# A change to a kernel

A Trainium2 kernel in raw Bass. Each change is traced through the code before it is run; then its result is given, and at the end why.

## The inputs

From the reference program:

~~~python
kernel_name = 'mk_xattn_seq_d1_seqx_r4_59fe81'
~~~

The reference program's inputs, by name, type and shape:

~~~text
x: float32 [2, 1024, 256]
ctx_1024: float32 [2, 77, 256]
L0_xattn_Wq_s: float32 [16, 256, 16]
L0_xattn_bq_s: float32 [16, 16]
L0_xattn_Wk_s: float32 [16, 256, 16]
L0_xattn_bk_s: float32 [16, 16]
L0_xattn_Wv_s: float32 [16, 256, 16]
L0_xattn_bv_s: float32 [16, 16]
L0_xattn_W1: float32 [256, 256]
L0_xattn_b1: float32 [256]
L0_xattn_g1: float32 [256]
L0_xattn_be1: float32 [256]
L0_xattn_Wq_c: float32 [16, 256, 16]
L0_xattn_bq_c: float32 [16, 16]
L0_xattn_Wk_c: float32 [16, 256, 16]
L0_xattn_bk_c: float32 [16, 16]
L0_xattn_Wv_c: float32 [16, 256, 16]
L0_xattn_bv_c: float32 [16, 16]
L0_xattn_W2: float32 [256, 256]
L0_xattn_b2: float32 [256]
L0_xattn_g2: float32 [256]
L0_xattn_be2: float32 [256]
L0_xattn_g3: float32 [256]
L0_xattn_be3: float32 [256]
L0_xattn_Wf1: float32 [256, 1024]
L0_xattn_bf1: float32 [1024]
L0_xattn_Wf2: float32 [1024, 256]
L0_xattn_bf2: float32 [256]
~~~

## The kernel

This version passes the check below. Parts that the changes do not touch are left out, as marked.

~~~python
from contextlib import ExitStack
import concourse.bass as bass
from concourse import mybir
ALU = mybir.AluOpType
ACT = mybir.ActivationFunctionType
AX = mybir.AxisListType
F32 = mybir.dt.float32
F32R = mybir.dt.float32r
BF16 = mybir.dt.bfloat16
P = 128
B, T, C, H, D = 2, 1024, 256, 16, 16
S_CTX = 77
# ... lines 13 to 17 left out
CHUNK = 512
CT = CHUNK // P
NCH = B * T // CHUNK
TILES = T // P
GH = 4
NG = B * H // GH
GW = GH * D
PARTS = 3
QP = [0, 0, 0, 1, 1, 2]
KP = [0, 1, 2, 0, 1, 0]
ROWS = D * len(QP)
Q_RUNS = [(0, 0, 3), (3, 1, 2), (5, 2, 1)]
K_RUNS = [(0, 0, 3), (3, 0, 2), (5, 0, 1)]
ROWS_S = ROWS + PARTS
SCALE = float(D) ** 0.5
NEG = -1e30
BANK = 512
# ... lines 35 to 37 left out
BQ_S, BK_S, BQ_C, BK_C, G1, BE1, G2, BE2, G3, BE3, BF1 = 0, 2, 4, 6, 8, 10, 12, 14, 16, 18, 20
# ... lines 39 to 41 left out
class Attention:
    def __init__(self, causal, keys, slots, before):
        self.causal, self.keys, self.slots = causal, keys, slots
        self.nb = len(slots)
# ... lines 46 to 48 left out
        for tiles in ([[0], [1], [2], [3], [4, 5], [6, 7]] if causal else [[0]]):
            off, pieces = 0, []
            for i in tiles:
                w = T - i * P if causal else T
                pieces.append((i, T - w, w, off))
                off += w
            self.steps.append((pieces, off))
        self.n_steps = len(self.steps)
        if causal:
            self.units = [(ui, h, k) for ui, (_, width) in enumerate(self.steps)
                          for h in range(GH) for k in range(-(-width // BANK))]
        else:
            self.units = [(0, h, k) for k in range(T // BANK) for h in range(GH)]
        self.pieces, self.product_at = [], {}
        if causal:
            for ui, (tiles, _) in enumerate(self.steps):
                self.pieces.append((ui, [(n, bank) for n, tile in enumerate(tiles)
                                         for bank in range(tile[1] // BANK, 2)]))
                to = (ui + 1) % self.n_steps
                self.product_at[self.first_unit(to + 1) - 1] = (ui + 1 == self.n_steps, ui)
# ... lines 69 to 71 left out
        self.n_copies = 1 if causal else 2
        self.chunks = []
        for t in range(TILES):
            keys_t = (t + 1) * P if causal else keys
            for s in range(0, keys_t, BANK):
                w = min(BANK, keys_t - s)
                nh = min(BANK // w, GH)
                self.chunks += [(t, h, nh, s, w) for h in range(0, GH, nh)]
        self.late_chunk = [c[0] >= CT for c in self.chunks].index(True) if causal else 0
# ... lines 81 to 83 left out
        self.before = before
# ... lines 85 to 96 left out
    def probs_slot(self, g, ui):
        return (self.n_steps * g + ui + (not self.causal)) % P_SLOTS
# ... lines 99 to 107 left out
    def spread(self, costs):
# ... lines 109 to 113 left out
    def place(self, events, starts, length, chunk_starts, shifts):
        unit_at = self.spread([self.unit_width(u) + BANK for u in range(len(self.units))])
        chunk_at = self.spread([nh * w + 64 for _, _, nh, _, w in self.chunks])
        for g in range(NG):
            for c in range(len(self.chunks)):
                events.append((chunk_starts[g] + length * chunk_at[c], 0, ("chunk", self, g, c)))
            events.append((shifts[g], 0, ("shift", self, g)))
            for u in range(len(self.units)):
                t = starts[g] + length * unit_at[u]
                events.append((t, 1, ("score", self, g, u)))
                if u in self.product_at:
                    lag, n = self.product_at[u]
                    if g >= lag:
# ... lines 127 to 132 stand in the diff
SELF_EARLY = [14, 18, 22, 26, 30, 36, 44]
def order():
    events = []
    starts = [g * SELF_US for g in range(NG)]
    SELF.place(events, starts, SELF_US, [t - 1.35 * SELF_US for t in starts], [t - 0.23 * SELF_US for t in starts])
    crossed = [END + t for t in (0.0, 6.5, 13.5, 20.1, 58.0, 64.5, 74.0, 80.5)]
    leads = [17.0, 17.0, 15.0, 13.0, 13.0, 14.0, 16.5, 17.0]
    CROSS.place(events, crossed, CROSS_US, [t - a for t, a in zip(crossed, leads)],
                [t - a + CROSS_US + 1.8 for t, a in zip(crossed, leads)])
    def add(t, *what):
        events.append((t, 3, what))
    add(END + 2.9, "product", SELF, NG - 1, SELF.n_pieces - 1)
    for g in range(NG):
        after = starts[g + 1] if g + 1 < NG else END
        add(after + (5.4 if g + 1 < NG else 3.2), "copy", SELF, g, 0)
        add(after + (5.5 if g + 1 < NG else 4.6), "packed", SELF, g)
        if g % 2:
            at = after + (10.1 if g + 1 < NG else 8.0)
            add(at, "inverted", SELF, g)
            add(at + 0.1, "stored", SELF, g)
            add(at + 0.1, "spread", SELF, g)
            add(at + 8.8, "divided", SELF, g)
    for g in range(NG):
        nxt = crossed[g] + CROSS_US
        add(nxt - 0.07 * CROSS_US, "product", CROSS, g, 0)
        if g + 1 < NG:
            add(nxt + 0.45 * CROSS_US, "product", CROSS, g, 1)
# ... lines 160 to 176 stand in the diff
    add(crossed[-1] + CROSS_US - 0.2, "inverted", CROSS, NG - 3)
    for n, t in enumerate([5.2 * SELF_US, 5.8 * SELF_US, END + 17.0, END + 17.1]):
        for half in range(2):
            add(t + (1.5 if n < 2 else 0.05) * half, "rows", SELF, n, half)
        add((t + 6.0, t + 6.0, END + 18.0, END + 19.0)[n], "norm", SELF, n)
    for n, t in enumerate([6.25 * SELF_US, 6.6 * SELF_US, END + 21.0, END + 23.0]):
        for kc in range(KC):
            add(t + 0.4 * kc, "turn", SELF, n, kc)
        for hh in range(2):
            add(t + 3.0 + 1.0 * hh, "qproj", SELF, n, hh)
            add(t + 5.0 + 1.0 * hh, "second", SELF, n, hh)
# ... lines 188 to 196 stand in the diff
            add(w2 + 3.0 * n + 1.5 * half, "rows", CROSS, n, half)
        add(w2 + 8.0 + 3.0 * n, "norm", CROSS, n)
    add(END + 32.2, "weights", SELF, 0)
    add(END + 75.0, "raw", SELF, 0)
    events.sort(key=lambda e: e[:2])
    stream = [what for _, _, what in events] + [("product", CROSS, NG - 1, 1)]
    uses = [what for what in stream if what[0] in USES]
    count, kept = 0, []
    for what in stream:
        if what[0] in USES:
# ... lines 207 to 214 left out
    return sum(what[0] != "turn" for what in RING[:use + 1])
ACT_NORMS = [0, 1, 2, 3, 2 * NCH, 2 * NCH + 1]
def at_least(eng, sem, value):
    if not isinstance(value, int) or value > 0:
        eng.wait_ge(sem, value)
def build(nc, x, w_qkv, w_ctx, w_mid, w_f1, w_f2, ctx_t, cols, rows, out):
    x_d = x.rearrange("b t c -> (b t) c").rearrange("(n p) c -> p n c", p=P)
    out_d = out.rearrange("b t c -> (b t) c").rearrange("(n p) c -> p n c", p=P)
    q_dram = nc.dram_tensor("q_parts", (PARTS, NG, GW, T), BF16).ap()
# ... lines 224 to 229 stand in the diff
            return ctx.enter_context(nc.sbuf_tensor(name, shape, dt))
        def sem(name):
            return ctx.enter_context(nc.semaphore(name))
        xs = sb("xs", [P, NCH * CT, C])
        wmid = sb("wmid", [P, KC, 3 * C])
        col = sb("col", [P, NCOLS])
        row = sb("row", [P, 5, C])
# ... lines 237 to 239 left out
        neghalf = sb("neghalf", [P, CT])
        arena_h = sb("arena_h", [P, NG // 2 * T])
        heads_out = arena_h[:, :].rearrange("p (g t) -> p g t", g=NG // 2)
        recips = sb("recips", [P, T])
        sums = sb("sums", [P, 2 * GH * T // P])
# ... lines 245 to 247 left out
        ctxt = arena_h[:, n_qkv + n_ctx:n_qkv + n_ctx + KC * B * S_CTX].rearrange("p (k n) -> p k n", k=KC)
        with ExitStack() as self_only:
            arena_v = self_only.enter_context(nc.sbuf_tensor("arena_v", [P, NG * TILES * GW], F32))
# ... lines 251 to 255 left out
        v_ctx = sb("v_ctx", [S_CTX, NG, GW])
        with ExitStack() as between:
            xn_mid = between.enter_context(nc.sbuf_tensor("xn_mid", [P, 2, KC, CHUNK], F32))
        wf1_high = sb("wf1_high", [P, KC, FF], F32R)
        wf1r = (wf1_high[:, :, :], wf1_low[:, :, :])
        v_group = sb("v_group", [P, 2, TILES, GH, 32])
        out_t = sb("out_t", [P, 2, T])
        max_a = sb("max_a", [P, 2, GH, TILES])
        max_b = sb("max_b", [P, 2, GH, 4])
        neg_m = sb("neg_m", [P, GH * TILES])
        neg_r = sb("neg_r", [P, GH * TILES])
        shift = sb("shift", [P, PARTS, GH * TILES], BF16)
        shift_t = sb("shift_t", [PARTS * GH * TILES, P], BF16)
        parts = sb("parts", [P, 4, PARTS, CHUNK], BF16)
        stats = sb("stats", [P, CT, 6])
        mean_var = sb("mean_var", [P, 2, CT, 2])
        veps = sb("veps", [P, 2, CT])
        rstd = sb("rstd", [P, 2, CT])
        neg_mean = sb("neg_mean", [P, 2, CT])
        xn = sb("xn", [P, 2, CT, C])
        with ExitStack() as attention_only:
# ... lines 277 to 282 stand in the diff
        probs = arena_p[:, :].rearrange("p (s h t) -> p s h t", s=P_SLOTS, h=GH)
        wf2r = sb("wf2r", [P, 2, FF // P, C], F32R)
        hid_r = sb("hid_r", [P, 2, FF // P, CHUNK], F32R)
        xn_r = sb("xn_r", [P, 2, 2, KC, CHUNK], F32R)
        sb("scratch_place", [P, 4 * 1024])
        wqkv_r = sb("wqkv_r", [P, 2, KC, 3 * C], F32R)
        at = [4 * 1024]
        def scratch(*shape):
# ... lines 291 to 298 left out
            return a.rearrange("p (" + " ".join(names) + ") -> p " + " ".join(names),
                               **{k: s for k, s in zip(names, shape)})
        xn_t = scratch(2, KC, CHUNK)
        rest = scratch(4, CHUNK)
        full = rest[:, 0:2, :]
        rest_mid = arena_v[:, 0:4 * CHUNK].rearrange("p (a b) -> p a b", a=4)
        def normed_t(k, kc):
            return xn_mid[:, k % 2, kc, :] if NCH <= k < 2 * NCH else xn_t[:, k % 2, kc, :]
        ps = ctx.enter_context(nc.psum_tensor("ps", [P, 8, 512], F32))
        acc = ps[:, 6:8, :].rearrange("p b (j c) -> p (b j) c", c=C)
        out_region = ps[:, 6:8, :].rearrange("p b n -> p (b n)")
        def m_bank(use):
            return ps[:, S_BANKS + use % M_BANKS, :]
        x_in = [sem(f"x_in{n}") for n in range(NCH)]
        wqkv_in, col_in, row_in, ctx_in, mid_in, ff_in = (sem(n) for n in
            ("wqkv_in", "col_in", "row_in", "ctx_in", "mid_in", "ff_in"))
        consts = sem("consts")
        ln_stats, ln_var, ln_veps, ln_rstd, ln_done = (sem(n) for n in
            ("ln_stats", "ln_var", "ln_veps", "ln_rstd", "ln_done"))
        ln_neg, ln_pow = sem("ln_neg"), sem("ln_pow")
        bias_added = sem("bias_added")
        tp_full, tp_read = sem("tp_full"), sem("tp_read")
        ring_full = sem("ring_full")
# ... lines 322 to 327 stand in the diff
        xn_full, xn_low = sem("xn_full"), sem("xn_low")
        hid_full, hid_done, hid_low = sem("hid_full"), sem("hid_done"), sem("hid_low")
        out_done = sem("out_done")
        class Sems:
            def __init__(self, pre, a, first=None):
                s = lambda name: sem(f"{pre}_{name}")
                self.q_in = [s(f"q_in{p}") for p in range(a.nb)]
                self.k_in = s("k_in")
                self.shift_in = [s(f"shift_in{p}") for p in range(a.nb)]
# ... lines 337 to 344 left out
        S1, S2 = Sems("self", SELF), Sems("cross", CROSS)
        of = {SELF: S1, CROSS: S2}
        scores, exps, pv = sem("scores"), sem("exps"), sem("pv")
        use_full, use_read = sem("use_full"), sem("use_read")
        maxima, shift_step = sem("maxima"), sem("shift_step")
# ... lines 350 to 355 left out
        U_KC, U_QC, U_H = 4 * NCH, 4 * NCH + 2, 4 * NCH + 2 + 2 * NCH
        def split_unit(u):
            if u < U_KC:
                n, s = divmod(u, 4)
                dst, c0 = (k_dram, BK_S) if s % 2 else (q_dram, BQ_S)
                hh = s // 2
            elif u < U_QC:
                hh = u - U_KC
                d = [kc_dram[:, 4 * b + 2 * hh:4 * b + 2 * hh + 2, :, :] for b in range(B)]
                return B * S_CTX, BK_C + hh, [(a.rearrange("p g r t -> (g r) p t"), b * S_CTX, S_CTX)
# ... lines 366 to 371 stand in the diff
            return CHUNK, c0 + hh, [(a.rearrange("p g r t -> (g r) p t"), 0, CHUNK)]
        def parts_landed(u):
            return 16 * sum(2 if U_KC <= v < U_QC else 1 for v in range(u % 4, u + 1, 4))
        def rest_of(u, width):
            return (rest_mid if u >= U_QC else rest)[:, u % 4, 0:width]
        def qproj_use(u):
            return USE_AT["qproj", SELF, (u - U_QC) // 2, u % 2]
        def split_from(u, width):
            return m_bank(qproj_use(u))[:, 0:width] if u >= U_QC else ps[:, unit_bank(u), 0:width]
# ... lines 381 to 384 left out
        def pack_sums(eng, a, s, g):
# ... lines 386 to 389 left out
            r0 = GW * (g % 2)
            eng.dma_start(sums[r0:r0 + GW, :],
                          out_t[1::2 * D, g % 2, :].rearrange("h (s c) -> h s c", c=sums.shape[1]))\
                .then_inc(s.sums_in[g % 2], 16)
        def pack_heads(eng, a, s, g):
            eng.wait_ge(s.out_copied, a.n_copies * (g + 1))
            r0 = GW * (g % 2)
            eng.dma_start(heads_out[r0:r0 + GW, g // 2, :],
# ... lines 398 to 401 left out
        def _(sp):
            sp.dma_start(xs[:, 0:CT, :], x_d[:, 0:CT, :]).then_inc(x_in[0], 16)
            sp.dma_start(col[:, :], cols).then_inc(col_in, 16)
            sp.dma_start(wqkv[:, :, :], w_qkv.rearrange("(k p) n -> p k n", p=P)).then_inc(wqkv_in, 16)
            for n in range(1, NCH):
                sp.dma_start(xs[:, n * CT:(n + 1) * CT, :], x_d[:, n * CT:(n + 1) * CT, :]).then_inc(x_in[n], 16)
                if n == 1:
                    sp.dma_start(row[:, :, :], rows.rearrange("(o r) c -> o r c", o=1).to_broadcast([P, 5, C]))\
                        .then_inc(row_in, 16)
            sp.dma_start(wctx[:, :, :], w_ctx.rearrange("(k p) n -> p k n", p=P)).then_inc(ctx_in, 16)
            sp.dma_start(ctxt[:, :, :], ctx_t.rearrange("(k p) n -> p k n", p=P)).then_inc(ctx_in, 16)
            sp.dma_start(wmid[:, :, :], w_mid.rearrange("(k p) n -> p k n", p=P)).then_inc(mid_in, 16)
            def store_parts(u):
                width, _, dsts = split_unit(u)
                sp.wait_ge(split_p, u + 1)
                for dst, c0, w in dsts:
                    sp.dma_start(dst, parts[:, u % 4, :, c0:c0 + w]).then_inc(parts_out[u % 4], 16)
            def load_blocks(src, dst, which, gs, arrived, lo=0, hi=None, blks=range(len(QP))):
                for blk in blks:
                    r0, n = next((b * D + blk - b, n) for b, _, n in Q_RUNS if b <= blk < b + n)
                    sp.dma_start(dst[r0:r0 + (D - 1) * n + 1:n, :, lo:hi],
                                 src[which[blk], gs, :, lo:hi].rearrange("g (d h) t -> d g h t", d=D))\
                        .then_inc(arrived, 16)
            def load_half(half):
                lo, hi = half * CHUNK, (half + 1) * CHUNK
                arrived = S1.q_in[0] if half else half_in
                for slot in range(2):
                    sp.wait_ge(parts_out[slot], parts_landed(4 * half + slot))
                load_blocks(q_dram, q_stack[:, 0, :, :], QP, slice(0, 1), arrived, lo, hi)
                load_blocks(k_dram, k_self[:, 0, :, :], KP, slice(0, 1), arrived, lo, hi)
            def load_run(src, dst, g, arrived, blk, part, n, same):
# ... lines 433 to 439 stand in the diff
                        sp.wait_ge(scores, SELF.units_to(g - a.nb + 1))
                elif g < a.nb:
                    held = max(n for n in range(NG) if n % SELF.nb == slot % SELF.nb)
                    sp.wait_ge(scores, SELF.units_to(held + 1))
# ... lines 444 to 450 stand in the diff
                        load_run(k_dram, k_self[0:ROWS, slot, :, :], g, s.q_in[g % a.nb],
                                 *K_RUNS[n - len(Q_RUNS)], False)
            def load_shift(a, g, use):
                sp.wait_ge(use_read, dve_uses(use))
                for k in range(PARTS):
                    n = GH * TILES
                    dst = q_stack[ROWS + k:ROWS + k + 1, a.slots[g % a.nb], :, :]
                    sp.dma_start(dst.rearrange("o h (i t) -> o (h i) t", t=P), shift_t[k * n:(k + 1) * n, :])\
                        .then_inc(of[a].shift_in[g % a.nb], 16)
            def store_recips(a, g):
                s = of[a]
                sp.wait_ge(s.recips_done, g // 2 + 1)
                dst = recip_dram[0 if a.causal else 1, g // 2]
                sp.dma_start(dst.rearrange("h (s c) -> (h s) c", c=sums.shape[1]), sums[:, :])\
                    .then_inc(s.recips_stored, 16)
            def spread_recips(a, g):
                s = of[a]
                dst = recip_dram[0 if a.causal else 1, g // 2]
# ... lines 469 to 472 left out
                sp.dma_start(recips[:, :], dst.rearrange("h (o t) -> h o t", o=1).to_broadcast([2 * GH, D, T]))\
                    .then_inc(s.recips_in, 16)
            def self_loads(g, u):
# ... lines 476 to 478 left out
                if g and u < 2 * len(Q_RUNS):
                    if g - 1 + SELF.nb < NG:
                        load_stacks(SELF, g - 1 + SELF.nb, [u])
# ... lines 482 to 485 left out
            def attention():
                for op, a, *what in STREAM:
                    if op == "use" and what[1][0] == "shift":
                        load_shift(a, what[1][2], what[0])
                    elif op == "packed":
                        pack_sums(sp, a, of[a], *what)
                        pack_heads(sp, a, of[a], *what)
                    elif op == "stored":
                        store_recips(a, *what)
                    elif op == "spread":
                        spread_recips(a, *what)
                    elif op == "score" and a.causal:
                        self_loads(*what)
# ... lines 499 to 511 stand in the diff
                        sp.dma_start(wf2, w_f2.rearrange("(k p) n -> p k n", p=P)).then_inc(ff_in, 16)
                pack_sums(sp, CROSS, S2, NG - 2)
                pack_heads(sp, CROSS, S2, NG - 2)
                pack_heads(sp, CROSS, S2, NG - 1)
                store_recips(CROSS, NG - 1)
                spread_recips(CROSS, NG - 1)
            def wait_parts(units):
                for slot in range(4):
                    sp.wait_ge(parts_out[slot], parts_landed(max(u for u in range(units) if u % 4 == slot)))
            for u in range(U_QC):
                if u in (NCH, 2 * NCH):
                    load_half(u // NCH - 1)
                if u == 3 * NCH:
                    wait_parts(2 * NCH)
                    load_stacks(SELF, 1)
                store_parts(u)
            load_stacks(SELF, 2)
            wait_parts(U_QC)
            attention()
            for n in range(NCH):
                for half in range(2):
                    sp.wait_ge(acc_read, 2 * a_at["f", n] + half + 1)
                    t0 = n * CT + 2 * half
                    sp.dma_start(out_d[:, t0:t0 + 2, :], xs[:, t0:t0 + 2, :]).then_inc(out_done, 16)
            sp.wait_ge(out_done, 16 * 2 * NCH)
        @block.gpsimd
        def _(pool):
            c = [0]
            def made(ins, n=1):
                ins.then_inc(consts, 1)
# ... lines 542 to 552 left out
            def ln_root(k):
# ... lines 554 to 556 left out
                if k in ACT_NORMS:
                    pool.tensor_scalar(neg_mean[:, k % 2, :], mean_var[:, k % 2, :, 0], -1.0, None, ALU.mult)\
# ... lines 559 to 562 left out
                if k in ACT_NORMS:
                    pool.wait_ge(ln_pow, ACT_NORMS.index(k) + 1)
                    pool.wait_ge(ln_neg, ACT_NORMS.index(k) + 1)
                    pool.tensor_tensor(neg_mean[:, k % 2, :], neg_mean[:, k % 2, :], rstd[:, k % 2, :], ALU.mult)\
                        .then_inc(ln_rstd, 1)
            def add_bias(k):
                n = k % NCH
                r = (B1, B2, BF2)[k // NCH]
                pool.wait_ge(ln_done, CT * (k + 1))
                if k == 0:
                    pool.wait_ge(row_in, 16)
                for j in range(CT):
                    xt = xs[:, n * CT + j, :]
                    ins = pool.tensor_tensor(xt, xt, row[:, r, :], ALU.add)
                ins.then_inc(bias_added, 1)
            def third_parts(*units):
                for u in units:
                    width, _, _ = split_unit(u)
                    p = parts[:, u % 4, :, 0:width]
# ... lines 582 to 588 left out
            def set_v(g):
                pool.wait_ge(acc_read, 2 * a_at["v", 1 + 2 * (g // (NG // B))] + 2)
                if g > 1:
                    pool.wait_ge(pv, SELF.pieces_to(g - 1))
                pool.tensor_copy(v_group[:, g % 2, :, :, 0::2],
                                 v_self[:, g, :, :].rearrange("p i (h d) -> p i h d", d=D)).then_inc(S1.v_set, 1)
            def set_v_ctx():
                pool.wait_ge(acc_read, 2 * a_at["vc", 0] + 2)
                pool.wait_ge(pv, SELF.pieces_to(NG - 1))
                pool.wait_ge(S1.masked, SELF.kt * (NG - 1) + 1)
                pool.memset(v_group[64:P, 0, :, :, :], 0.0).then_inc(S2.v_set, 1)
                pool.wait_ge(S2.v_set, 1)
                pool.memset(v_group[0:S_CTX, 0, :, :, 1::2], 1.0).then_inc(S2.v_set, 1)
                pool.tensor_copy(v_group[0:S_CTX, 0, :, :, 0::2],
                                 v_ctx[:, :, :].rearrange("p g (h d) -> p g h d", d=D)).then_inc(S2.v_set, 1)
# ... lines 604 to 612 stand in the diff
                pool.tensor_tensor(neg_r[:, :], neg_m[:, :], shift[:, 0, :], ALU.subtract).then_inc(shift_step, 1)
                pool.wait_ge(shift_step, base + 3)
                pool.tensor_copy(shift[:, 1, :], neg_r[:, :]).then_inc(shift_step, 1)
                pool.wait_ge(shift_step, base + 4)
                pool.tensor_tensor(shift[:, 2, :], neg_r[:, :], shift[:, 1, :], ALU.subtract).then_inc(shift_step, 1)
            def mask(g, ui):
                pool.wait_ge(exps, SELF.units_to(g, ui + 1))
                for i, q0, w, off in SELF.steps[ui][0]:
                    blk = probs[:, SELF.probs_slot(g, ui), :, off:off + P]
                    pool.affine_select(out=blk, in_=blk, compare_op=ALU.is_ge, fill=0.0, base=0,
                                       pattern=[[0, GH], [1, P]], channel_multiplier=-1).then_inc(S1.masked, 1)
            def attention():
                set_v(0)
                for op, a, *what in STREAM:
                    if op == "use" and what[1][0] == "chunk" and what[1][3] + 1 == len(a.chunks):
                        split_shift(a, what[1][2])
                    elif op == "norm":
                        ln_root((NCH if a.causal else 2 * NCH) + what[0])
                    elif op == "bias":
                        add_bias(NCH + what[0])
                    elif op == "weights":
                        pool.wait_ge(ff_in, 16)
                        weight_halves(*wf1r, wf1, wf1_halves)
                    elif op == "second":
                        third_parts(U_QC + 2 * what[0] + what[1])
                    elif op == "score" and a.causal and a.step_end(*what) is not None:
# ... lines 639 to 666 left out
            made(pool.memset(k_self[ROWS:ROWS_S, :, :, :], 1.0))
            pool.wait_ge(consts, 9)
            third_parts(*range(12, U_QC))
            pool.wait_ge(acc_full, 2 * a_at["v", NCH - 1] + 2)
            pool.wait_ge(split_p, U_QC)
            made(pool.memset(probs[64:P, 2, :, SELF.steps[2][1]:T], 0.0))
            pool.wait_ge(consts, 10)
            attention()
            pool.wait_ge(pv, CROSS.pieces_to(NG))
# ... lines 676 to 684 left out
        def _(act):
            def copy_half(k, kc, bank):
# ... lines 687 to 693 left out
                if kc == 0 and 2 * NCH + 2 <= k:
                    act.wait_ge(ring_full, U_QC + 8 * (k - 2 * NCH - 2) + 8)
# ... lines 696 to 708 left out
            def first_part(u):
                width, c, _ = split_unit(u)
                if u < U_QC:
# ... lines 712 to 714 left out
                if u >= 4:
                    act.wait_ge(parts_out[u % 4], parts_landed(u - 4))
                nc.scalar.activation(parts[:, u % 4, 0, 0:width], split_from(u, width), ACT.Identity,
                                     bias=col[:, c:c + 1]).then_inc(split_a, 1)
            def second_part(u):
                width, _, _ = split_unit(u)
                if u < U_QC:
# ... lines 722 to 724 left out
                nc.scalar.activation(parts[:, u % 4, 1, 0:width], rest_of(u, width), ACT.Copy)\
                    .then_inc(split_b, 1)
            def split(units):
                first_part(units[0])
                for u, after in zip(units, units[1:]):
# ... lines 730 to 740 left out
            def copy_out(a, g, n):
# ... lines 742 to 749 left out
                w = T // a.n_copies
                nc.scalar.activation(out_t[:, g % 2, n * w:(n + 1) * w], out_region[:, n * w:(n + 1) * w],
                                     ACT.Copy).then_inc(s.out_copied, 1)
            def attention():
                for op, a, *what in STREAM:
                    if op == "score":
                        exp(a, *what)
                    elif op == "copy":
                        copy_out(a, *what)
                    elif op == "norm" and not a.causal and what[0] == 0:
                        apply_norm(2 * NCH)
                    elif op == "use" and what[1][0] == "turn":
                        copy_half(NCH + what[1][2], what[1][3], m_bank(what[0]))
                    elif op == "use" and what[1][0] == "qproj":
                        first_part(U_QC + 2 * what[1][2] + what[1][3])
                    elif op == "second":
                        second_part(U_QC + 2 * what[0] + what[1])
                copy_norm(2 * NCH)
                for n in range(CROSS.n_copies):
                    copy_out(CROSS, NG - 1, n)
                pack_sums(act, CROSS, S2, NG - 1)
            def apply_norm(k):
# ... lines 772 to 775 left out
                for j in range(CT):
                    nc.scalar.activation(xn[:, p, j, :], xs[:, k % NCH * CT + j, :], ACT.Identity,
# ... lines 778 to 790 left out
            split(range(4 * (NCH - 1), U_QC))
            act.wait_ge(split_p, U_QC)
# ... lines 793 to 812 left out
        def _(pe):
            def turn_norm(k):
                i, p = k, k % 2
                pe.wait_ge(ln_done, CT * (k + 1))
                for kc in range(KC):
                    at_least(pe, tp_read, 2 * (i - 1) + kc + 1)
                    for j in range(CT):
                        ins = nc.tensor.transpose(ps[:, kc, j * P:(j + 1) * P], xn[:, p, j, kc * P:(kc + 1) * P],
                                                  identf[:, :])
                    ins.then_inc(tp_full, 1)
            def ring_free(u):
                if u < U_KC:
# ... lines 825 to 827 left out
                    elif c == 3 or c == 0 and n:
                        pe.wait_ge(split_v, (u - 3 if c else u - 1) + 1)
                elif u < U_QC:
# ... lines 831 to 834 left out
                elif u - 4 >= U_H:
                    pe.wait_ge(hid_done, u - 4 - U_H + 1)
            def project(u, k, weights, rhs, width, n_terms=KC):
                ring_free(u)
                for t in range(n_terms):
                    ins = nc.tensor.matmul(ps[:, unit_bank(u), 0:width], weights(t), rhs(t),
                                           start=(t == 0), stop=(t == n_terms - 1))
                ins.then_inc(ring_full, 1)
            def rows_product(key, lhs_t, rhs, n_k):
                i = a_at[key]
                for half in range(2):
                    at_least(pe, acc_read, 2 * (i - 1) + half + 1)
                    if key[0] == "v":
                        pe.wait_ge(split_v, 4 * key[1] + 2 + half)
                    for j in (2 * half, 2 * half + 1):
                        for k in range(n_k):
                            ins = nc.tensor.matmul(acc[:, j, :], lhs_t(k, j), rhs(k), start=(k == 0),
                                                   stop=(k == n_k - 1))
                    ins.then_inc(acc_full, 1)
            def qkv(n):
# ... lines 855 to 859 left out
                for s in range(4):
                    c0 = (0, 2, 1, 3)[s] * P
                    project(4 * n + s, n, lambda t: wqkv_r[:, terms[t][1], terms[t][0], c0:c0 + P],
                            lambda t: xn_r[:, terms[t][2], p, terms[t][0], :], CHUNK, len(terms))
# ... lines 864 to 869 left out
            def context():
                pe.wait_ge(ctx_in, 32)
                for hh in range(2):
                    project(U_KC + hh, 0, lambda kc: wctx[:, kc, hh * P:(hh + 1) * P], lambda kc: ctxt[:, kc, :],
                            B * S_CTX)
                i = a_at["vc", 0]
                pe.wait_ge(acc_read, 2 * i)
                pe.wait_ge(split_v, U_QC)
                for b in range(B):
                    for kc in range(KC):
                        ins = nc.tensor.matmul(acc[0:S_CTX, 2 * b, :], ctxt[:, kc, b * S_CTX:(b + 1) * S_CTX],
                                               wctx[:, kc, C:2 * C], start=(kc == 0), stop=(kc == KC - 1))
                    ins.then_inc(acc_full, 1)
# ... lines 883 to 888 stand in the diff
                if c == 0 and g == 0 and a.causal:
                    pe.wait_ge(half_in, 16 * 2 * len(QP))
                elif c == (a.late_chunk if g == 0 else 0):
# ... lines 892 to 905 stand in the diff
                        ins = nc.tensor.matmul(m_bank(use)[:, o + w - P:o + w], identb[:, :], maskb[:, :],
                                               start=False, stop=True)
                return ins
            def shift_rows(use, a, g):
                pe.wait_ge(shift_step, 5 * (a.group0 + g + 1))
                dst = m_bank(use).bitcast(BF16)[0:PARTS * GH * TILES, 0:P]
                return nc.tensor.transpose(dst, shift[:, :, :].rearrange("p a b -> p (a b)"), identb[:, :])
            def rows(use, a, n, half):
                b, t0 = n // 2, n % 2 * CHUNK + 2 * half * P
                pe.wait_ge(of[a].heads_done, KC * (b + 1))
                if a.causal and n == 0:
                    pe.wait_ge(mid_in, 16)
                w0 = W1 if a.causal else W2
                for j in range(2):
                    for kc in range(KC):
                        ins = nc.tensor.matmul(m_bank(use)[:, j * C:(j + 1) * C],
                                               heads_out[:, KC * b + kc, t0 + j * P:t0 + (j + 1) * P],
                                               wmid[:, kc, w0:w0 + C], start=(kc == 0), stop=(kc == KC - 1))
                return ins
            def turn(use, n, kc):
                pe.wait_ge(ln_done, CT * (NCH + n + 1))
                for j in range(CT):
                    ins = nc.tensor.transpose(m_bank(use)[:, j * P:(j + 1) * P],
                                              xn[:, n % 2, j, kc * P:(kc + 1) * P], identf[:, :])
                return ins
            def qproj(use, n, hh):
                pe.wait_ge(tp_read, 2 * (NCH + n) + 2)
                for kc in range(KC):
                    ins = nc.tensor.matmul(m_bank(use), wmid[:, kc, WQ_C + hh * P:WQ_C + (hh + 1) * P],
                                           normed_t(NCH + n, kc), start=(kc == 0), stop=(kc == KC - 1))
                return ins
            def score(a, g, u):
                ui, h, k = a.units[u]
                unit = a.units_to(g) + u
                if u == 0:
                    pe.wait_ge(of[a].shift_in[g % a.nb], 16 * PARTS * (g // a.nb + 1))
                at_least(pe, exps, unit - S_BANKS + 1)
                for i, q0, w, off in a.steps[ui][0]:
                    lo, hi = max(off, k * BANK), min(off + w, (k + 1) * BANK)
# ... lines 945 to 951 stand in the diff
                ui, parts_of = a.pieces[n]
                tiles, s = a.steps[ui][0], of[a]
                if a.causal:
                    pe.wait_ge(s.masked, a.kt * g + tiles[-1][0] + 1)
                    if ui == 0:
                        pe.wait_ge(s.v_set, g + 1)
                        at_least(pe, s.out_copied, g)
                else:
                    pe.wait_ge(exps, a.units_to(g) + GH * (n + 1))
# ... lines 961 to 965 left out
                slot = a.probs_slot(g, ui)
                for m, bank in parts_of:
                    i, q0, w, off = tiles[m]
                    lo, hi = max(q0, BANK * bank), BANK * (bank + 1)
                    last = i == a.kt - 1 or a.causal and bank == 0 and i == 3
                    for h in range(GH):
                        v = v_group[:, g % 2, i, h, :] if a.causal else v_group[:, 0, g, h, :]
                        o = off + lo - q0
                        ins = nc.tensor.matmul(out_region[32 * h:32 * h + 32, lo:hi], v,
                                               probs[:, slot, h, o:o + hi - lo],
                                               start=(i == 0), stop=last, skip_group_check=True)
                ins.then_inc(pv, 1)
# ... lines 978 to 985 left out
            def attention(lo, hi=None):
                for op, a, *what in STREAM[lo:hi]:
                    if op == "score":
                        score(a, *what)
                    elif op == "product":
                        product(a, *what)
                    elif op == "use":
# ... lines 993 to 996 left out
                        elif kind == "shift":
                            shift_rows(use, a, *which).then_inc(use_full, 1)
                        elif kind == "rows":
                            rows(use, a, *which).then_inc(use_full, 1)
                        elif kind == "turn":
# ... lines 1002 to 1014 left out
            pe.wait_ge(split_v, U_QC)
# ... lines 1016 to 1018 left out
            pe.wait_ge(exps, CROSS.units_to(NG))
            def heads_product(k, s, w0):
                b, t0 = k % NCH // 2, k % 2 * CHUNK
                pe.wait_ge(s.heads_done, KC * (b + 1))
                rows_product(("w", k), lambda kc, j: heads_out[:, KC * b + kc, t0 + j * P:t0 + (j + 1) * P],
# ... lines 1024 to 1028 left out
            def feed_out(n):
                pe.wait_ge(hid_low, (FF // P) * (n + 1))
                if n == 0:
                    pe.wait_ge(wf2_halves, 2)
                    pe.wait_ge(S2.out_copied, CROSS.n_copies * NG)
# ... lines 1034 to 1036 left out
            def hidden(n):
                k = 2 * NCH + n
                pe.wait_ge(xn_low, KC * (n + 1))
                for f in range(FF // P):
# ... lines 1041 to 1043 left out
                    for i, (kc, hw, hx) in enumerate(terms):
                        ins = nc.tensor.matmul(ps[:, 2 + u % 4, :], wf1r[hw][:, kc, f * P:(f + 1) * P],
                                               xn_r[:, hx, k % 2, kc, :], start=(i == 0),
                                               stop=(i == len(terms) - 1))
                    ins.then_inc(ring_full, 1)
# ... lines 1049 to 1056 left out
        def _(dve):
            def ln_sums(k):
                n, p = k % NCH, k % 2
                at_least(dve, ln_var, k)
                at_least(dve, ln_done, CT * (k - 1))
                for j in range(CT):
                    nc.vector.bn_stats(stats[:, j, :], xs[:, n * CT + j, :]).then_inc(ln_stats, 1)
                dve.wait_ge(ln_stats, CT * (k + 1))
                for j in range(CT):
                    ins = nc.vector.bn_aggr(mean_var[:, p, j, :], stats[:, j, :])
                ins.then_inc(ln_var, 1)
            def ln_apply(k):
# ... lines 1069 to 1072 left out
                for j in range(CT):
                    nc.vector.tensor_scalar(xn[:, p, j, :], xs[:, n * CT + j, :], mean_var[:, p, j, 0:1],
                                            rstd[:, p, j:j + 1], ALU.subtract, ALU.mult).then_inc(ln_done, 1)
            def split(u):
# ... lines 1077 to 1079 left out
                nc.vector.scalar_tensor_tensor(rest_of(u, width), split_from(u, width), col[:, c:c + 1],
                                               parts[:, u % 4, 0, 0:width], ALU.add, ALU.subtract)\
                    .then_inc(split_v if u < U_QC else use_read, 1)
            def add_v(n):
                b, i0 = n // 2, (n % 2) * CT
                for half in range(2):
                    dve.wait_ge(acc_full, 2 * a_at["v", n] + half + 1)
                    for j in (2 * half, 2 * half + 1):
                        dst = v_self[:, 4 * b:4 * b + 4, i0 + j, :]
                        ins = nc.vector.tensor_tensor(dst, acc[:, j, :].rearrange("p (g c) -> p g c", g=4),
                                                      row[:, BV_S, :].rearrange("p (g c) -> p g c", g=4), ALU.add)
                    ins.then_inc(acc_read, 1)
            def add_half(bank, n, half):
                xt = xs[:, n * CT + 2 * half:n * CT + 2 * half + 2, :]
                return nc.vector.tensor_tensor(xt, bank, xt, ALU.add)
            def add_rows(key, n, bias_k):
                i = a_at[key]
                dve.wait_ge(bias_added, bias_k + 1)
                for half in range(2):
                    dve.wait_ge(acc_full, 2 * i + half + 1)
                    add_half(acc[:, 2 * half:2 * half + 2, :], n, half).then_inc(acc_read, 1)
                dve.wait_ge(acc_read, 2 * i + 2)
            def chunk(use, a, g, c):
                t, h0, nh, s0, w = a.chunks[c]
                n, p = a.group0 + g, g % 2
                if c == 0:
                    at_least(dve, shift_step, 5 * (n - 2) + 1)
                    at_least(dve, maxima, n - 1)
                dst = max_b[:, p, h0:h0 + nh, t - 4:t - 3] if s0 else max_a[:, p, h0:h0 + nh, t:t + 1]
                nc.vector.tensor_reduce(dst, m_bank(use)[:, 0:nh * w].rearrange("p (h w) -> p h w", h=nh),
                                        AX.X, ALU.max).then_inc(use_read, 1)
                if c + 1 == len(a.chunks):
                    dve.wait_ge(use_read, dve_uses(use))
                    late = max_a[:, p, :, 4:8]
                    nc.vector.tensor_tensor(late, late, max_b[:, p, :, :] if a.causal else late, ALU.max)\
                        .then_inc(maxima, 1)
            def shift_rows(use, a, g):
                if a.group0 + g:
                    b, h = (a, g - 1) if g else (a.before, NG - 1)
                    dve.wait_ge(of[b].shift_in[h % b.nb], 16 * PARTS * (h // b.nb + 1))
                src = m_bank(use).bitcast(BF16)[0:PARTS * GH * TILES, 0:P]
                nc.vector.tensor_copy(shift_t[:, :], src).then_inc(use_read, 1)
            def rows(use, a, n, half):
                norm = (NCH if a.causal else 2 * NCH) + n
                dve.wait_ge(bias_added, norm - NCH + 1)
                add_half(m_bank(use).rearrange("p (j c) -> p j c", c=C), n, half).then_inc(use_read, 1)
# ... lines 1126 to 1132 left out
            def divide_heads(a, g):
# ... lines 1134 to 1137 left out
                nc.vector.tensor_tensor(o, o, recips[:, :], ALU.mult).then_inc(of[a].heads_done, 1)
# ... lines 1139 to 1254 left out
~~~

## The check

Each version is built for the chip and then run in the instruction-level simulator with its race detector on. The run must end, and the outputs must be finite and agree with the reference within bounds. A version can fail by a data race, a semaphore race, a deadlock, NaN or inf, wrong values, a read of memory that it has not written, or a refusal by the build. The simulator fills memory that was never written with NaN and refuses most reads of bytes that still belong to an earlier tile. The race detector takes semaphore waits and drains, with what follows from them, as order. Queue order serves between TensorE's matmuls and transposes, except in the row-tile case below; on another engine it does not order a compute instruction's write after an earlier compute instruction's read, whatever the distance. It also counts as data races, when nothing orders them, two engines on one PSUM bank and 32-partition quadrant, reads included; two matmuls from different row tiles of one tiling mode into one bank and quadrant; and two Pool instructions in which different Q7 cores both read or both write the same 16 partitions, the cores being counted from each operand's start partition. A wait on an engine's compute instruction covers its earlier compute instructions. Most reads of SBUF or PSUM bytes last written under another tensor's name are refused, padding included.

## Change 1, to the kernel above

~~~diff
--- before.py
+++ after.py
@@ -127,6 +127,7 @@
                         events.append((t, 2, ("product", self, g - lag, n)))
 SELF = Attention(True, T, slots=(0, 1, 2), before=None)
 CROSS = Attention(False, S_CTX, slots=(2, 0, 3, 1, 4), before=SELF)
+HALVED = (4, 5)
 USES = ("chunk", "shift", "rows", "turn", "qproj")
 SELF_US, CROSS_US = 26.0, 6.5
 END = NG * SELF_US
@@ -160,17 +161,16 @@
     for g in range(NG - 1):
         nxt = crossed[g] + CROSS_US
         for n in range(2):
-            add(nxt + (0.46 + 0.5 * n) * CROSS_US, "copy", CROSS, g, n)
+            add(END + 16.5 if (g, n) == (1, 1) else nxt + (0.46 + 0.5 * n) * CROSS_US, "copy", CROSS, g, n)
         if g < NG - 2:
-            add(nxt + 1.1 * CROSS_US, "packed", CROSS, g)
-        if g == 1:
-            add(nxt + 1.6 * CROSS_US, "inverted", CROSS, g)
-            add(nxt + 1.62 * CROSS_US, "stored", CROSS, g)
-            add(nxt + 1.64 * CROSS_US, "spread", CROSS, g)
-            add(nxt + 2.9 * CROSS_US, "divided", CROSS, g)
+            add(END + (16.6, 31.58)[g - 1] if g in (1, 2) else nxt + 1.1 * CROSS_US, "packed", CROSS, g)
+    add(END + 17.5, "inverted", CROSS, 1)
+    add(END + 17.6, "stored", CROSS, 1)
+    add(END + 17.7, "spread", CROSS, 1)
+    add(END + 31.9, "divided", CROSS, 1)
     add(END + 51.9, "inverted", CROSS, 3)
     add(END + 52.0, "stored", CROSS, 3)
-    add(END + 56.0, "spread", CROSS, 3)
+    add(END + 53.4, "spread", CROSS, 3)
     add(END + 67.0, "divided", CROSS, 3)
     add(crossed[-1] + CROSS_US, "stored", CROSS, NG - 3)
     add(crossed[-1] + CROSS_US, "spread", CROSS, NG - 3)
@@ -188,9 +188,9 @@
     for n, t in enumerate([END + 9.0, END + 13.0, END + 32.0, END + 32.1]):
         add(t, "bias", SELF, n)
     for g, t in enumerate([7.1 * SELF_US, 7.15 * SELF_US, 7.2 * SELF_US, END + 0.5]):
-        add(t, "load", CROSS, g)
-    for g, t in zip(range(NG // B, NG), (31.5, 31.6, 40.0, 53.5)):
-        add(END + t, "load", CROSS, g)
+        add(t, "load", CROSS, g, None)
+    for g, half, t in ((4, 0, 27.5), (5, 0, 28.5), (4, 1, 31.5), (5, 1, 31.55), (6, None, 31.6), (7, None, 53.5)):
+        add(END + t, "load", CROSS, g, half)
     w2 = END + 70.0
     for n in range(2):
         for half in range(2):
@@ -224,6 +224,7 @@
     k_dram = nc.dram_tensor("k_parts", (PARTS, NG, GW, T), BF16).ap()
     qc_dram = nc.dram_tensor("qc_parts", (PARTS, NG, GW, T), BF16).ap()
     recip_dram = nc.dram_tensor("recip_rows", (2, NG // 2, 2 * GH, T), F32).ap()
+    qh_dram = nc.dram_tensor("qc_half_parts", (PARTS, 2, 2, GW, CHUNK), BF16).ap()
     kc_dram = nc.dram_tensor("kc_parts", (PARTS, NG, GW, S_CTX), BF16).ap()
     with ExitStack() as ctx:
         def sb(name, shape, dt=F32):
@@ -277,6 +278,7 @@
             stacks = attention_only.enter_context(nc.sbuf_tensor("stacks", [ROWS_S, 6, GH, T], BF16))
             arena_p = attention_only.enter_context(nc.sbuf_tensor("arena_p", [P, P_SLOTS * GH * T], F32))
         q_stack = stacks[:, 0:5, :, :]
+        q_cross = q_stack.rearrange("p n h t -> p n (h t)").rearrange("p n (s h t) -> p n s h t", s=2, h=GH)
         k_self = stacks[:, 3:6, :, :]
         k_ctx_row = stacks[:, 5, :, :].rearrange("p h t -> p (h t)")
         k_ctx = k_ctx_row[:, 0:NG * GH * S_CTX].rearrange("p (g h t) -> p g h t", g=NG, h=GH)
@@ -322,6 +324,7 @@
         acc_full, acc_read = sem("acc_full"), sem("acc_read")
         split_a, split_v, split_b, split_p = (sem(n) for n in ("split_a", "split_v", "split_b", "split_p"))
         half_in = sem("half_in")
+        q_half = [sem(f"q_half{p}") for p in range(2)]
         parts_out = [sem(f"parts_out{s}") for s in range(4)]
         wf1_halves, wf2_halves = sem("wf1_halves"), sem("wf2_halves")
         wqkv_halves, xn_low_a = sem("wqkv_halves"), sem("xn_low_a")
@@ -366,6 +369,9 @@
                                               for b, a in enumerate(d)]
             else:
                 n, hh = divmod(u - U_QC, 2)
+                if 4 * (n // 2) + 2 * hh == HALVED[0]:
+                    a = qh_dram[:, n % 2, :, :, :]
+                    return CHUNK, BQ_C + hh, [(a.rearrange("p g r t -> (g r) p t"), 0, CHUNK)]
                 dst, c0 = qc_dram, BQ_C
             b, t0 = n // 2, (n % 2) * CHUNK
             a = dst[:, 4 * b + 2 * hh:4 * b + 2 * hh + 2, :, t0:t0 + CHUNK]
@@ -433,7 +439,12 @@
                 rows_of = src[part:part + (1 if same else n), g, :, :].rearrange("p (d h) t -> d p (h t)", d=D)
                 sp.dma_start(dst[blk * D:(blk + n) * D, :, :].rearrange("p h t -> p (h t)"),
                              rows_of.to_broadcast([D, n, GH * T]) if same else rows_of).then_inc(arrived, 16)
-            def load_stacks(a, g, runs=range(2 * len(Q_RUNS))):
+            def load_half_stack(g, half, arrived, blk, part, n, same):
+                rows_of = qh_dram[part:part + (1 if same else n), half, g - HALVED[0], :, :]
+                rows_of = rows_of.rearrange("p (d h) t -> d p (h t)", d=D)
+                to = q_cross[blk * D:(blk + n) * D, CROSS.slots[g % CROSS.nb], half, :, :].rearrange("p h t -> p (h t)")
+                sp.dma_start(to, rows_of.to_broadcast([D, n, GH * CHUNK]) if same else rows_of).then_inc(arrived, 16)
+            def load_stacks(a, g, runs=range(2 * len(Q_RUNS)), half=None):
                 s, slot = of[a], a.slots[g % a.nb]
                 if a.causal:
                     if g >= a.nb:
@@ -444,7 +455,9 @@
                 else:
                     sp.wait_ge(scores, CROSS.units_to(g - a.nb + 1))
                 for n in runs:
-                    if n < len(Q_RUNS):
+                    if half is not None:
+                        load_half_stack(g, half, s.q_in[g % a.nb] if half else q_half[g % 2], *Q_RUNS[n], True)
+                    elif n < len(Q_RUNS):
                         load_run(q_dram if a.causal else qc_dram, q_stack[0:ROWS, slot, :, :], g, s.q_in[g % a.nb],
                                  *Q_RUNS[n], True)
                     elif a.causal:
@@ -499,13 +512,11 @@
                     elif op == "second":
                         store_parts(U_QC + 2 * what[0] + what[1])
                     elif op == "load":
-                        if what[0] < NG // B:
-                            wait_parts(U_QC + NCH)
-                        else:
-                            for n in range(NCH // 2, NCH):
-                                u = U_QC + 2 * n + what[0] % (NG // B) // 2
-                                sp.wait_ge(parts_out[u % 4], parts_landed(u))
-                        load_stacks(a, *what)
+                        g, half = what
+                        for n in range(2) if half is None else [half]:
+                            u = U_QC + 2 * (2 * (g // (NG // B)) + n) + g % (NG // B) // 2
+                            sp.wait_ge(parts_out[u % 4], parts_landed(u))
+                        load_stacks(a, g, range(len(Q_RUNS)), half)
                     elif op == "raw":
                         sp.wait_ge(split_p, U_H)
                         sp.wait_ge(ff_in, 16)
@@ -604,9 +615,12 @@
             def split_shift(a, g):
                 n = a.group0 + g
                 pool.wait_ge(maxima, n + 1)
-                m = max_a[:, g % 2, :, :].rearrange("p h i -> p (h i)")
+                m, to = max_a[:, g % 2, :, :].rearrange("p h i -> p (h i)"), neg_m[:, :]
+                if not a.causal and g in HALVED:
+                    m = max_a[:, g % 2, :, :].rearrange("p h (s i) -> p s h i", s=2)
+                    to = to.rearrange("p (s h i) -> p s h i", s=2, h=GH)
                 base = 5 * n
-                pool.tensor_scalar(neg_m[:, :], m, -1.0, None, ALU.mult).then_inc(shift_step, 1)
+                pool.tensor_scalar(to, m, -1.0, None, ALU.mult).then_inc(shift_step, 1)
                 pool.wait_ge(shift_step, base + 1)
                 pool.tensor_copy(shift[:, 0, :], neg_m[:, :]).then_inc(shift_step, 1)
                 pool.wait_ge(shift_step, base + 2)
@@ -883,6 +897,12 @@
             def k_rows(a, n, g, h, lo):
                 at = (g * GH + h) * S_CTX
                 return k_self[0:n, a.slots[g % a.nb], h, lo:lo + P] if a.causal else k_ctx_row[0:n, at:at + P]
+            def q_columns(a, g, n, h, lo, hi):
+                slot = a.slots[g % a.nb]
+                if a.causal or g not in HALVED:
+                    return q_stack[0:n, slot, h, lo:hi]
+                t0 = lo // CHUNK * CHUNK
+                return q_cross[0:n, slot, lo // CHUNK, h, lo - t0:hi - t0]
             def chunk(use, a, g, c):
                 s = of[a]
                 t, h0, nh, s0, w = a.chunks[c]
@@ -892,14 +912,19 @@
                     n_loads = len(Q_RUNS) * (1 + a.causal) * (g // a.nb + 1)
                     if a.causal and g % a.nb == 0:
                         n_loads += 2 * (len(QP) - len(Q_RUNS))
-                    pe.wait_ge(s.q_in[g % a.nb], 16 * n_loads)
+                    if not a.causal and g in HALVED:
+                        pe.wait_ge(q_half[g % 2], 16 * len(Q_RUNS))
+                    else:
+                        pe.wait_ge(s.q_in[g % a.nb], 16 * n_loads)
                     if g == 0 and not a.causal:
                         pe.wait_ge(s.k_in, 16 * len(KP))
+                elif not a.causal and g in HALVED and t == CT:
+                    pe.wait_ge(s.q_in[g % a.nb], 16 * len(Q_RUNS) * (g // a.nb + 1))
                 diagonal = a.causal and s0 + w == (t + 1) * P
                 slot = a.slots[g % a.nb]
                 for h in range(h0, h0 + nh):
                     o = (h - h0) * w
-                    ins = nc.tensor.matmul(m_bank(use)[:, o:o + w], q_stack[0:ROWS, slot, h, t * P:(t + 1) * P],
+                    ins = nc.tensor.matmul(m_bank(use)[:, o:o + w], q_columns(a, g, ROWS, h, t * P, (t + 1) * P),
                                            k_self[0:ROWS, slot, h, s0:s0 + w] if a.causal
                                            else k_ctx[0:ROWS, g, h, s0:s0 + w], start=True, stop=not diagonal)
                     if diagonal:
@@ -945,7 +970,8 @@
                     if lo < hi:
                         ins = nc.tensor.matmul(ps[:, unit % S_BANKS, lo - k * BANK:hi - k * BANK],
                                                k_rows(a, ROWS_S, g, h, i * P),
-                                               q_stack[:, a.slots[g % a.nb], h, q0 + lo - off:q0 + hi - off],
+                                               q_columns(a, g, ROWS_S, h, q0 + lo - off,
+                                                         q0 + hi - off),
                                                start=True, stop=True)
                 ins.then_inc(scores, 1)
             def product(a, g, n):
~~~

### Trace

1. Hunks in order.
 - `HALVED = (4, 5)`: new constant.
 - `order()`: moves CROSS `copy` (1,1), `packed` 1 and 2, and `inverted/stored/spread/divided` 1; moves `spread` 3 from 56.0 to 53.4.
 - Loads: gain a half argument, and groups 4 and 5 load in two halves.
 - `qh_dram`: new DRAM tensor (3, 2, 2, 64, 512).
 - `q_cross`: second view of `q_stack`.
 - `q_half`: two semaphores.
 - `split_unit`: redirects two units to `qh_dram`.
 - `load_half_stack`, `load_stacks`, the "load" branch: new DMAs and narrower `parts_out` waits.
 - `split_shift`: permutes `neg_m`.
 - `q_columns`, `chunk`, `score`: new operand view and waits.

2. Stream order. A load event is `("load", CROSS, g, None)` or carries 0/1. Does `None` break the sort? The key is `e[:2]`, so the third element is never compared. The "load" branch unpacks `g, half = what`, which matches the two trailing elements.

3. Moved CROSS events, with END as zero. `crossed[1]`=6.5, so nxt=13.0.
 - `product` (1,0) is at 12.545, `product` (1,1) at 15.925, `copy` (1,0) at 15.99, `copy` (1,1) at 16.5, `packed` 1 at 16.6, then `inverted` 17.5, `stored` 17.6, `spread` 17.7 and `divided` 31.9.
 - Group 0: `copy` (0,1) at 12.74, `packed` 0 at 13.65, both before 17.5.
 - Group 2: nxt=20.0, `copy` (2,1) at 26.24, `packed` 2 at 31.58.
 - Each consumer follows its producer in the one stream that all engines walk, so these dependencies point backwards and form no cycle.

4. Could the earlier `spread` 1 overwrite `recips` while SELF still divides? SELF group 7 is divided at 8.0+8.8=16.8, before 17.7. The wait inside `spread_recips` is among omitted lines, but the event order that it would need is preserved. `spread` 3 at 53.4 follows `divided` 1 at 31.9 and `stored` 3 at 52.0.

5. `sums` and `out_t` reuse. `packed` 2 now comes later, still after `stored` 1 (17.6) and before `inverted` 3 (51.9). `out_t` slot 0, which it reads, is next written by `copy` (4,0), at nxt 64.5+2.99. Slot 1 is rewritten by `copy` (3,0) at 29.59, after `packed` 1. The guards in `copy_out` and `pack_sums` are left out; no reversal of their order appears.

6. `heads_out` index 0 is written by `packed` 1 earlier than before. SELF rows 0 and 1 read it around 5.2 and 5.8 × 26. `pack_heads` waits `out_copied`, whose copy follows a later PE product, and TensorE matmuls complete in program order. That closes the WAR.

7. Unit numbers: U_KC=16, U_QC=18, U_H=26. Which units reach `qh_dram`? `4 * (n // 2) + 2 * hh == 4` holds for n=2, hh=0 (u=22) and n=3, hh=0 (u=24). Each returns one destination, so the one-DMA count assumed by `parts_landed` is unchanged. The destination `[:, n % 2]` has shape (3,2,64,512); `(g r)` merges because g strides 64·512 and r strides 512. That gives [128,3,512], matching `parts[:, u % 4, :, 0:512]`.

8. Load waits. For g=4 or 5, half 0: u=18+2·(2+0)+0=22; half 1: 24. For g=6 or 7: 23 and 25. For g=0: 18 and 20; g=2: 19 and 21. These are exactly the units whose groups are `4*b + 2*hh` onward. The removed `wait_parts(U_QC + NCH)` covered 18..21 on all slots; each load still waits for both units it reads. The context units 16 and 17 are covered by `wait_parts(U_QC)` before `attention()`.

9. Can a later unit's increments meet such a wait early? Unit u+4 shares the slot, but ACT rewrites `parts` only after `parts_landed(u - 4)`, and the store follows `split_p`. Units do not overlap in one slot, so the Trainium skill's warning about two DMAs in flight on one semaphore does not reach u against u+4.

10. Does SP reach a load before its store? `second` for n=2 is at 26.0 and 27.0, for n=3 at 28.0 and 29.0. Loads: (4,0) 27.5, (5,0) 28.5, (4,1) 31.5, (5,1) 31.55, 6 at 31.6. All follow their stores, so SP does not block itself.

11. Slot freedom. g=4 uses slot 4, held=7, so the wait is `SELF.units_to(8)`; slot 4 is also `k_self` index 1, used last by group 7. g=5 uses slot 2 and waits `CROSS.units_to(1)`, group 0 being its last user. Both halves run these waits.

12. `load_half_stack` layout. Source (1,64,512) becomes d=16, p, (h t)=2048; h strides 512, so the merge is contiguous, then it broadcasts to [16,n,2048]. Destination `q_cross[.., slot, half]` is 2048 contiguous elements on n·16 partitions. Row order d·n+part equals that of `load_run`.

13. Semaphores. Half 0 adds 3·16=48 to `q_half[g%2]`, each used by one group; `chunk` waits 48. Half 1 adds 48 to `q_in[4]` for g=4 (wait 48) and to `q_in[0]` for g=5, where group 0 gave 48 (wait 96). CROSS has one chunk per t, so the `elif ... t == CT` fires at c=4, before the first read of half 1. Group 6 waits `q_in[1]`≥96, as its loads supply.

14. Query addresses. `chunk` t=3: lo=384, half 0, columns 384..512; t=4: half 1, columns 0..128; t=7: 384..512. `score` with k=1: lo=512, `q_cross[0:99, slot, 1, h, 0:512]`. Neither crosses the half boundary, and all are unit-step.

15. Do the shift rows land in the halved order? `load_shift` still writes row index j at linear j·128. For g=4 and 5, `split_shift` puts j=s·16+h·4+i, giving s·2048+h·512+i·128, exactly `q_cross` (s h t). Its input strides are (4,8,1) over max_a, its output contiguous: three free dims on Pool in SBUF. Later steps are elementwise, so the permutation carries through. The preceding readers of `neg_m` were waited on by `base + 3`.

16. Loads of 4 and 5 finish before their shift: chunks begin near 45 and 50.5, shifts at 53.3 or later. `score` waits `shift_in`, and the earlier chunk on PE already waited both halves.

17. Forecast: no fault is found. The riskiest new access is the read of the halved layout with its shift rows; `to.rearrange("p (s h i) -> p s h i", s=2, h=GH)` matches it, and the `t == CT` wait orders half 1. The residual risk lies in omitted waits around `sums`, `recips` and `out_t`, whose event order stays intact. The version should pass.

Verdict before the run: it passes the check (chance of passing: 88 in 100).

### Result

The version passed the check. It also gave the right result on a Trainium2 chip.

## Why change 1 passed

A near version was refused by the build:

~~~text
AssertionError: Cannot rearrange SBTensorHandle or PSumTensorHandle across different partitions
  line 404, in build: @block.sync
  line 547, in _: attention()
  line 519, in attention: store_parts(U_QC + 2 * what[0] + what[1])
  line 423, in store_parts: p = p.rearrange("(x h) p t -> x h p t", h=GH)
~~~

From that version to this one (the hunks that bear on the fault; 5 others are left out):

~~~diff
--- before.py
+++ after.py
@@ -222,6 +223,7 @@
     q_dram = nc.dram_tensor("q_parts", (PARTS, NG, GW, T), BF16).ap()
     k_dram = nc.dram_tensor("k_parts", (PARTS, NG, GW, T), BF16).ap()
-    qc_dram = nc.dram_tensor("qc_parts", (PARTS, NG, D, 2, GH, CHUNK), BF16).ap()
+    qc_dram = nc.dram_tensor("qc_parts", (PARTS, NG, GW, T), BF16).ap()
     recip_dram = nc.dram_tensor("recip_rows", (2, NG // 2, 2 * GH, T), F32).ap()
+    qh_dram = nc.dram_tensor("qc_half_parts", (PARTS, 2, 2, GW, CHUNK), BF16).ap()
     kc_dram = nc.dram_tensor("kc_parts", (PARTS, NG, GW, S_CTX), BF16).ap()
     with ExitStack() as ctx:
@@ -368,7 +370,8 @@
             else:
                 n, hh = divmod(u - U_QC, 2)
-                g0 = 4 * (n // 2) + 2 * hh
-                a = qc_dram[:, g0:g0 + 2, :, n % 2, :, :]
-                return CHUNK, BQ_C + hh, [(a.rearrange("p g d h t -> (g d) h p t"), 0, CHUNK)]
+                if 4 * (n // 2) + 2 * hh == HALVED[0]:
+                    a = qh_dram[:, n % 2, :, :, :]
+                    return CHUNK, BQ_C + hh, [(a.rearrange("p g r t -> (g r) p t"), 0, CHUNK)]
+                dst, c0 = qc_dram, BQ_C
             b, t0 = n // 2, (n % 2) * CHUNK
             a = dst[:, 4 * b + 2 * hh:4 * b + 2 * hh + 2, :, t0:t0 + CHUNK]
@@ -419,8 +422,5 @@
                 sp.wait_ge(split_p, u + 1)
                 for dst, c0, w in dsts:
-                    p = parts[:, u % 4, :, c0:c0 + w]
-                    if u >= U_QC:
-                        p = p.rearrange("(x h) p t -> x h p t", h=GH)
-                    sp.dma_start(dst, p).then_inc(parts_out[u % 4], 16)
+                    sp.dma_start(dst, parts[:, u % 4, :, c0:c0 + w]).then_inc(parts_out[u % 4], 16)
             def load_blocks(src, dst, which, gs, arrived, lo=0, hi=None, blks=range(len(QP))):
                 for blk in blks:
@@ -440,16 +440,9 @@
                 sp.dma_start(dst[blk * D:(blk + n) * D, :, :].rearrange("p h t -> p (h t)"),
                              rows_of.to_broadcast([D, n, GH * T]) if same else rows_of).then_inc(arrived, 16)
-            def load_cross(g, half, arrived, blk, part, n, same):
-                rows_of = qc_dram[part:part + (1 if same else n), g, :, :, :, :]
-                to = q_cross[blk * D:(blk + n) * D, CROSS.slots[g % CROSS.nb], :, :, :]
-                if half is None:
-                    to = to.rearrange("p s h t -> p (s h t)")
-                    rows_of = rows_of.rearrange("p d s h t -> d p (s h t)")
-                else:
-                    to = to[:, half, :, :].rearrange("p h t -> p (h t)")
-                    rows_of = rows_of[:, :, half, :, :].rearrange("p d h t -> d p (h t)")
-                if same:
-                    rows_of = rows_of.to_broadcast([D, n, GH * T if half is None else GH * CHUNK])
-                sp.dma_start(to, rows_of).then_inc(arrived, 16)
+            def load_half_stack(g, half, arrived, blk, part, n, same):
+                rows_of = qh_dram[part:part + (1 if same else n), half, g - HALVED[0], :, :]
+                rows_of = rows_of.rearrange("p (d h) t -> d p (h t)", d=D)
+                to = q_cross[blk * D:(blk + n) * D, CROSS.slots[g % CROSS.nb], half, :, :].rearrange("p h t -> p (h t)")
+                sp.dma_start(to, rows_of.to_broadcast([D, n, GH * CHUNK]) if same else rows_of).then_inc(arrived, 16)
             def load_stacks(a, g, runs=range(2 * len(Q_RUNS)), half=None):
                 s, slot = of[a], a.slots[g % a.nb]
@@ -623,5 +617,5 @@
                 pool.wait_ge(maxima, n + 1)
                 m, to = max_a[:, g % 2, :, :].rearrange("p h i -> p (h i)"), neg_m[:, :]
-                if not a.causal:
+                if not a.causal and g in HALVED:
                     m = max_a[:, g % 2, :, :].rearrange("p h (s i) -> p s h i", s=2)
                     to = to.rearrange("p (s h i) -> p s h i", s=2, h=GH)
@@ -904,6 +898,7 @@
                 at = (g * GH + h) * S_CTX
                 return k_self[0:n, a.slots[g % a.nb], h, lo:lo + P] if a.causal else k_ctx_row[0:n, at:at + P]
-            def q_columns(a, n, slot, h, lo, hi):
-                if a.causal:
+            def q_columns(a, g, n, h, lo, hi):
+                slot = a.slots[g % a.nb]
+                if a.causal or g not in HALVED:
                     return q_stack[0:n, slot, h, lo:hi]
                 t0 = lo // CHUNK * CHUNK
@@ -918,5 +913,5 @@
                     if a.causal and g % a.nb == 0:
                         n_loads += 2 * (len(QP) - len(Q_RUNS))
-                    if not a.causal and g in (4, 5):
+                    if not a.causal and g in HALVED:
                         pe.wait_ge(q_half[g % 2], 16 * len(Q_RUNS))
                     else:
@@ -924,5 +919,5 @@
                     if g == 0 and not a.causal:
                         pe.wait_ge(s.k_in, 16 * len(KP))
-                elif not a.causal and g in (4, 5) and t == CT:
+                elif not a.causal and g in HALVED and t == CT:
                     pe.wait_ge(s.q_in[g % a.nb], 16 * len(Q_RUNS) * (g // a.nb + 1))
                 diagonal = a.causal and s0 + w == (t + 1) * P
~~~

The riskiest place is the query layout of groups 4 and 5, where two halves share one slot and each half holds its four heads side by side. It holds because all regrouping is done on the DRAM side or in the free dimension. `split_unit` sends units 22 and 24 to `qh_dram` through `a.rearrange("p g r t -> (g r) p t")`, and `store_parts` passes `parts[:, u % 4, :, c0:c0 + w]` with its 128 partitions untouched in dim 0. The heads are gathered on the load side by `rows_of.rearrange("p (d h) t -> d p (h t)", d=D)`, again on DRAM.

The near version gave `qc_dram` separate `D, 2, GH` dims and split the SBUF source instead: `p.rearrange("(x h) p t -> x h p t", h=GH)`. The message names that line; the builder refuses to rearrange an SBUF handle across partitions. The rule comes from the message. The Trainium skill's DMA page agrees: the partition comes from dim 0 only.

The numbers then fit: `split_shift` places row s·16+h·4+i, which `load_shift` lands at s·2048+h·512+i·128, where `q_columns` reads. `chunk` waits 48 on `q_half` before half 0, and at `t == CT` waits 48 or 96 on `q_in` before half 1.

The trace in hindsight. The forecast was right. Step 7 decided it, with step 12: the store keeps its 128 partitions whole and the regrouping falls on `qh_dram`. Step 15 closed the matching order of the shift rows, and step 13 the two-half waits. Steps 4 and 5 rested on waits inside left-out lines of `spread_recips`, `copy_out` and `pack_sums`; the result settles those doubts for the simulator's check, and the chip run gave the right result as well.

To carry over. When a change regroups data between an SBUF tile and DRAM by DMA, check which side carries the rearrange: splitting the SBUF partition dim into two is refused by the build, while the same split on the DRAM side passed here.
